# A change to a kernel

A Trainium2 kernel in raw Bass. Each change is traced through the code before it is run; then its result is given, and at the end why.

## The inputs

From the reference program:

~~~python
kernel_name = 'mk_gnn_preln_d4_gnn_r8_1a58f6'
~~~

The reference program's inputs, by name, type and shape:

~~~text
x: float32 [1250, 512]
src: int32 [40000]
dst: int32 [40000]
edge_attr_20: float32 [40000, 20]
edge_attr_4: float32 [40000, 4]
edge_type_32: int32 [40000]
edge_weight: float32 [40000]
edge_weight1: float32 [40000, 1]
L0_gnn_bases: float32 [8, 512, 512]
L0_gnn_w_comp: float32 [32, 8]
L0_gnn_h_bias: float32 [512]
L1_gnn_W1: float32 [512, 512]
L1_gnn_b1: float32 [512]
L1_gnn_W2: float32 [512, 512]
L1_gnn_b2: float32 [512]
L2_gnn_w_in2f_s: float32 [128, 32]
L2_gnn_w_in2f_v: float32 [128, 32]
L2_gnn_W1: float32 [20, 32]
L2_gnn_b1: float32 [32]
L2_gnn_W2: float32 [32, 192]
L2_gnn_b2: float32 [192]
L2_gnn_w_f2o1_s: float32 [64, 128]
L2_gnn_w_f2o1_v: float32 [64, 128]
L2_gnn_w_f2o2_s: float32 [128, 128]
L2_gnn_w_f2o2_v: float32 [128, 128]
L3_gnn_label: int32 [1]
L3_gnn_W1_l: float32 [512, 512]
L3_gnn_W1_r: float32 [512, 512]
L3_gnn_b1: float32 [512]
L3_gnn_W2_l: float32 [512, 512]
L3_gnn_W2_r: float32 [512, 512]
L3_gnn_b2: float32 [512]
~~~

## The kernel

This version passes the check below. Parts that the changes do not touch are left out, as marked.

~~~python
import concourse.bass as bass
from concourse import mybir
from contextlib import ExitStack
P = 128
NODES, FEAT, EDGES = 1250, 512, 40000
BLOCKS = -(-NODES // P)
LAST = NODES - (BLOCKS - 1) * P
HALF = BLOCKS // 2
KIN = FEAT // P
CHUNKS = 320
REAL_CHUNKS = -(-EDGES // P)
TAIL = EDGES - (REAL_CHUNKS - 1) * P
BASES, RELS = 8, 32
WIN = 12
WINDOWS = -(-NODES // WIN)
DSTP = WINDOWS * WIN + 4
AWIN = WIN * BLOCKS
HOTW = max(P, AWIN)
SPREAD = BASES * WIN
FULL_QUADS = REAL_CHUNKS // 4
REST = REAL_CHUNKS - 4 * FULL_QUADS
RING = 8
QUAD = 4
PAIRS = 3
LAPS = REAL_CHUNKS // (4 * RING)
ATTS = 4
STEPS = 81
PLACES = STEPS * QUAD
RADIALS = -(-STEPS // QUAD)
SLOTS = RADIALS * QUAD * QUAD * P
ROW = 32
ZROW = 128
FILLS = 21
YCOL, RCUT, DSTC, SRCC = 20, 24, 25, 26
RAD, HID = 20, 32
MSG = 256
PADDST = 4096
LOG2 = 0.6931471805599453
IS3 = 3.0 ** -0.5
EPS = 1e-5
NEAR = 31
RING_H = 4
GROUPS = [(0, 3 * P), (3 * P, 6 * P), (6 * P, NODES)]
TURNED = KIN * len(GROUPS)
UPPER_FIRST = [9, 5, 6, 7, 8, 0, 1, 2, 3, 4]
ADJ_ORDER = [9, 0, 5, 1, 6, 2, 7, 3, 8, 4]
ETS = 8
SLICES = CHUNKS // QUAD // ETS
NEAR_CHUNKS, SELF = 94, 8
SOON, SOON_BLOCKS, SOON_CHUNKS = 4, 5, 215
DONE_BY = [106, 148, 180, 207, 231]
JOINS = [0, 20, 26, 52, 52, 84, 84, 84, 84, 84]
BANKS = [4, 5, 6, 3, 4, 0, 1, 2, 3, 4]
PACK = 1 << 16
OFFSET = 1 << 24
assert EDGES // P + BLOCKS <= PLACES
assert (EDGES - (SELF * BLOCKS - 1) * P) // P + BLOCKS <= STEPS * (QUAD - 1) and SELF * BLOCKS <= STEPS
def rows(n):
    return P if n < BLOCKS - 1 else LAST
class Count:
    def __init__(self):
        self.n = 0
    def up(self):
        self.n = self.n + 1
        return 1
def graph_layers(nc, src, dst, dst_next, etype, norm, attr, x, bases, w_comp, h_bias, g_w1, g_b1, g_w2, g_b2,
# ... lines 67 to 71 left out
    ALU, ACT = mybir.AluOpType, mybir.ActivationFunctionType
    h_rows = nc.dram_tensor("h_rows", (NODES, FEAT), f32).ap()
    x1_rows = nc.dram_tensor("x1_rows", (HALF * P, FEAT), f32).ap()
    slots = nc.dram_tensor("slots", (SLOTS, ROW), f32).ap()
    u_rows = nc.dram_tensor("u_rows", (NODES, P), f32).ap()
    u_soon = nc.dram_tensor("u_soon", (SOON_BLOCKS * P, P), f32).ap()
    ctx = ExitStack()
    with ctx:
        def sb(scope, name, shape, dt):
            return scope.enter_context(nc.sbuf_tensor(name, shape, dt))
        def sem(name):
            return ctx.enter_context(nc.semaphore(name))
# ... lines 84 to 190 left out
        py = sb(late, "py", [P, 2, QUAD, 2 * HID], f32)
# ... lines 192 to 204 left out
        b_b = sb(late, "b_b", [P, FEAT], f32)
        ws_t = sb(late, "ws_t", [P, HID], f32)
        wv_t = sb(late, "wv_t", [P, HID], f32)
        sb(late, "spare_3", [P, PLACES], f32)
        shared = ExitStack()
# ... lines 210 to 239 left out
        ssp = flat[:, 8 * P:14 * P].rearrange("p (a j n) -> p a j n", a=2, j=3)
        sv_t = at[:, :, :, :, :].rearrange("p a s c w -> p a s (c w)")
        u_out = agg[:, BLOCKS * P:2 * BLOCKS * P].rearrange("p (n f) -> p n f", f=P)
        w1_t = [xt[:, 0, :], xt[:, 1, :], z[:, 3, 4, 0:FEAT], z[:, 3, 5, 0:FEAT]]
        ps_all = ctx.enter_context(nc.psum_tensor("ps", [P, 8, 512], f32))
        ps = [ps_all[:, i, :] for i in range(8)]
        acc = ps_all[:, 3:8, :].rearrange("p i n -> p (i n)")
        def semaphores(names):
            return [sem(n) for n in names.split()]
        ld_tab, ld_wc, ld_bias, st_h, st_zero, ld_w12, st_u, ld_mp, ld_mq, ld_x1 = semaphores(
            "ld_tab ld_wc ld_bias st_h st_zero ld_w12 st_u ld_mp ld_mq ld_x1")
        st_soon = sem("st_soon")
        ld_x = semaphores("ld_xp0 ld_xp1 ld_xp2 ld_xp3 ld_xp4")
        ld_et, ld_norm, row_ok, sel_ok, et_ok, et_pe, wc_ok, wc_up, wc_low = semaphores(
            "ld_et ld_norm row_ok sel_ok et_ok et_pe wc_ok wc_up wc_low")
        ld_base = semaphores("ld_base0 ld_base1 ld_base2 ld_base3")
        ld_xl, ld_xz, ld_xh, st_x = semaphores("ld_xl ld_xz ld_xh st_x")
        ld_att, st_att = semaphores("ld_att0 ld_att1 ld_att2 ld_att3"), semaphores("st_att0 st_att1 st_att2 st_att3")
        ld_at = semaphores("ld_at0 ld_at1")
        st_o = semaphores("st_o0 st_o1")
        gathered = [sem(f"gathered{i}") for i in range(RING)]
        u_in = [sem(f"u_in{i}") for i in range(RING)]
        const, zero_ok, cnt_in, hit_ok, g_o, ga_o, z_zero, z_zero_a, et_hot, win_out, win_pe, cnt_pe, coef_pe, coef_ok, fit_ok = semaphores(
            "const zero_ok cnt_in hit_ok g_o ga_o z_zero z_zero_a et_hot win_out win_pe cnt_pe coef_pe coef_ok fit_ok")
        src_ok, hot_abs, hot_src = semaphores("src_ok hot_abs hot_src")
        ln_stat, ln_std, ln_rs, ln_h = semaphores("ln_stat ln_std ln_rs ln_h")
        idx_ok, spread_ok, z_pe, z_add = semaphores("idx_ok spread_ok z_pe z_add")
        edges_done = sem("edges_done")
        in_ok, rank_pe, rank_ok, cnt_zero = semaphores("in_ok rank_pe rank_ok cnt_zero")
        hot_ok, a_pe, a_add, ga_pe, cnt_done = semaphores(
            "hot_ok a_pe a_add ga_pe cnt_done")
        tile_pe, half_pe, o_free, o_done, att_ok = semaphores(
            "tile_pe half_pe o_free o_done att_ok")
        adj_act, adj_ok, deg_pe, deg_ok, deg_sq, dis_ok, bias_ok, low_ok = semaphores(
            "adj_act adj_ok deg_pe deg_ok deg_sq dis_ok bias_ok low_ok")
        h_row, tr_pe, ht_ok, lin_pe, hi_ok, agg_pe, pr_pe, out_ok = semaphores(
            "h_row tr_pe ht_ok lin_pe hi_ok agg_pe pr_pe out_ok")
        u_pe, u_ev, t_pe, t_act, h_pe, h_act, h_ok, w_pe, y_ok, p_ok, v_ok, m_ok, m_pe, agg_ok, pre_ok = semaphores(
            "u_pe u_ev t_pe t_act h_pe h_act h_ok w_pe y_ok p_ok v_ok m_ok m_pe agg_ok pre_ok")
        q_t, q_ev, q_o, q_act, q_ok, q_pe, q_x = semaphores("q_t q_ev q_o q_act q_ok q_pe q_x")
        dve_o, act_o = semaphores("dve_o act_o")
        at_free, near_pe, near_ev, node_pe, node_ok = semaphores("at_free near_pe near_ev node_pe node_ok")
        ld_w1, ld_mu, ld_w3, ld_next, split_ok = semaphores("ld_w1 ld_mu ld_w3 ld_next split_ok")
        TURN = (5, 4)
        HT = [0, BLOCKS, BLOCKS + TURNED, 2 * BLOCKS + TURNED, 3 * BLOCKS + TURNED, 3 * BLOCKS + 2 * TURNED]
        AGG = [0, TURNED, TURNED + BLOCKS, 2 * TURNED + BLOCKS, 2 * TURNED + 2 * BLOCKS]
        def ht_of(q):
            return q if q < BLOCKS else q + TURNED
        OCT = 2 * QUAD
        OCTS = REAL_CHUNKS // OCT
        LAST_ORDER = [HALF - 1, 0, 1, 2, 3]
        RANK_QUAD, SLOT_QUAD, SLOT_STEPS = 2, 2 + 2 * BLOCKS, 13
        CLEARED = BLOCKS * DSTP // 4
        TILES = BASES * KIN
        EARLY, LOWER, UPPER = JOINS[3], JOINS[HALF], JOINS[HALF] + TILES
        BASE_CHUNK, PER_CHUNK = 4 * (SLOT_QUAD + 4) + 4, (21, 50)
        COUNT_FROM = 8
        assert JOINS[1] + TILES == EARLY and LOWER == EARLY + TILES and REAL_CHUNKS == OCTS * OCT + 1
        def tile_of(s):
            return s % TILES if s < LOWER else s - LOWER
        def users(s):
            return [n for n in range(BLOCKS) if JOINS[n] <= s < JOINS[n] + TILES]
        ORDERED = [(s, n) for s in range(UPPER - KIN) for n in users(s)]
        EARLY_N = len([s for s, n in ORDERED if s < EARLY])
        COUNTED = len(ORDERED) - EARLY_N - COUNT_FROM
        def counted(i):
            there = max(0, min(REAL_CHUNKS, (i + 1 - COUNT_FROM) * REAL_CHUNKS // COUNTED))
            return there if there == REAL_CHUNKS else there // QUAD * QUAD
        def due(c):
            return max(0, min(EARLY_N, (c + 1 - BASE_CHUNK) * PER_CHUNK[0] // PER_CHUNK[1]))
        def tile_end(s):
            return len([1 for t, n in ORDERED if t <= s]) - EARLY_N - 1
        LOW_OCT, LOW_APART = counted(tile_end(LOWER + 6)) // OCT + 1, 5
        assert LOW_OCT * OCT + 3 * HALF * LOW_APART < REAL_CHUNKS - 2 * OCT
        assert all(due(DONE_BY[n]) <= ORDERED.index((JOINS[n], n)) for n in range(HALF - 2))
        REAL_QUADS = -(-REAL_CHUNKS // QUAD)
        ATT_DONE = [16 * len([t for t in range(REAL_CHUNKS) if t // QUAD % ATTS == slot]) for slot in range(ATTS)]
        def steps(eng, n, first, last, body, skip=0):
            for i in range(skip, first):
                body(i)
            with eng.Fori(first, n - last) as i:
                body(i)
            for i in range(n - last, n):
                body(i)
        def valid(st):
            return not isinstance(st, int) or 0 <= st < STEPS
        def at_step(st):
            return st, st // QUAD, st % 2, st % 8
        def u_ring(st):
            return u_first if isinstance(st, int) and st < RING else u
        def message_steps(eng, body):
            for st in range(8):
                body(*at_step(st))
            with eng.Fori(1, STEPS // 8) as i:
                for s8 in range(8):
                    body(i * 8 + s8, i * 2 + s8 // QUAD, s8 % 2, s8)
            for st in range(STEPS // 8 * 8, STEPS):
                body(st, st // QUAD, st % 2, st % 8)
        def more(r):
            return not isinstance(r, int) or r < RADIALS
        def loaded(r, rpar):
            return (r - rpar) * 8 + 16
        def lap16(st, s):
            return 2 * (st - s) + 16 * (s // 8) + 16
        def lap_u(st, s, columns):
            return 2 * columns * (st - s) + 16 * columns
        def in_reg(eng, value):
            return value if isinstance(value, int) else eng.to_reg(value)
        def after(eng, s, value):
            if not isinstance(value, int) or value > 0:
                eng.wait_ge(s, value)
        block = ctx.enter_context(nc.Block())
        @block.sync
        def _(sp):
# ... lines 354 to 380 left out
            def attributes(g, slot, lap):
                after(sp, st_att[slot], 16 * QUAD * lap)
                sp.dma_start(att_of[slot], attr[:, bass.ds(g * QUAD, QUAD), :]).then_inc(ld_att[slot], 16)
            def attribute_lap(i):
                for slot in range(ATTS):
                    attributes(ATTS * i + slot, slot, i)
# ... lines 387 to 392 left out
            def sorted_quad(qn, par):
                if not isinstance(qn, int) or qn >= 2:
                    sp.wait_ge(at_free, qn - 1)
                    sp.wait_ge(t_pe, qn - 1)
                    sp.wait_ge(y_ok, qn - 1)
                sp.dma_start(at[:, par, :, :, :].rearrange("p s c w -> p (s c w)"),
                             slots[bass.ds(qn * QUAD * QUAD * P, QUAD * QUAD * P), :].rearrange(
                                 "(p t) w -> p (t w)", p=P)).then_inc(ld_at[par], 16)
            for qn in range(2):
                sorted_quad(qn, qn)
            def sorted_pair(i):
                for par in range(2):
                    sorted_quad(2 * i + par, par)
            steps(sp, RADIALS // 2, 1, 0, sorted_pair, skip=1)
            sorted_quad(RADIALS - 1, 0)
            sp.wait_ge(u_ev, BLOCKS)
            sp.dma_start(os_t[0:2 * HID, :], m_os).then_inc(ld_mq, 16)
            for i in range(2):
                sp.dma_start(ov_t[2 * HID * i:2 * HID * (i + 1), :], m_ov).then_inc(ld_mq, 16)
            sp.dma_start(qs_t, m_qs).then_inc(ld_mq, 16)
            sp.dma_start(qv_t, m_qv).then_inc(ld_mq, 16)
# ... lines 414 to 429 left out
        def _(act):
            def normed_rows(k, i, n, src_t, to):
                r = rows(n)
                act.wait_ge(ln_rs, BLOCKS * k + i + 1)
                return nc.scalar.activation(to, src_t[0:r, n, :], ACT.Relu, bias=nmr[0:r, n:n + 1], scale=rstd[0:r, n:n + 1])
            def std_of(k, i, n):
                r = rows(n)
                act.wait_ge(ln_stat, BLOCKS * k + i + 1)
                nc.scalar.activation(std[0:r, n:n + 1], mv[0:r, n, 1:2], ACT.Sqrt, bias=epsb[0:r, :]).then_inc(ln_std, 1)
            def row_slot(q, n):
                after(act, tr_pe, q - RING_H + 1)
                return hr[0:rows(n), q % RING_H, :]
            def evacuate_transposed(q, n):
                r = rows(n)
                act.wait_ge(tr_pe, q + 1)
                nc.scalar.activation(ht[:, :, n * P:n * P + r],
                                     ps[TURN[q % 2]][:, :].rearrange("p (k c) -> p k c", k=KIN)[:, :, 0:r], ACT.Copy)\
                    .then_inc(ht_ok, 1)
            def upper_part(p, n, scale=1.0):
                r = rows(n)
                act.wait_ge(lin_pe, p + 1)
                nc.scalar.activation(hs[0:r, n, :], ps[6 + p % 2][0:r, :], ACT.Copy, scale=scale).then_inc(hi_ok, 1)
            def spread_by_node(lap, banks):
                act.wait_ge(node_pe, lap + 1)
                for j, bank in enumerate(banks):
                    a, b = j * 4 * P, min((j + 1) * 4 * P, NODES)
                    last = nc.scalar.activation(by_node[:, a:b], ps[bank][:, 0:b - a], ACT.Copy)
                last.then_inc(node_ok, 1)
            def turned(lap, to, function):
                for i in range(TURNED):
                    k, (a, b) = i % KIN, GROUPS[i // KIN]
                    act.wait_ge(out_ok, AGG[lap] + i + 1)
                    nc.scalar.activation(to[:, k, a:b], low[:, i % 2, 0:b - a], function, bias=b_a[:, k:k + 1]).then_inc(ht_ok, 1)
            act.wait_ge(const, 1)
            def clear(to, n):
                nc.scalar.activation(to, epsb[:, :].to_broadcast([P, n]), ACT.Copy, scale=0.0).then_inc(z_zero_a, 1)
            clear(zk[3][:, BLOCKS * FEAT:BASES * DSTP], BASES * DSTP - BLOCKS * FEAT)
            clear(zk[2][:, 0:BASES * DSTP // 2], BASES * DSTP // 2)
            for n in range(BLOCKS + 1):
                if n < BLOCKS:
                    std_of(0, n, n)
                if n == 1:
                    act.wait_ge(ld_wc, 16 * QUAD)
                    nc.scalar.activation(wc_part[:, 0, :], wc_blk[:, :], ACT.Copy).then_inc(wc_up, 1)
                if n:
                    normed_rows(0, n - 1, n - 1, x_in, x_in[0:rows(n - 1), n - 1, :]).then_inc(ln_h, 1)
                if n == 1:
                    act.wait_ge(wc_low, 1)
                    nc.scalar.activation(wc_part[:, 1, :], wc_blk[:, :], ACT.Copy).then_inc(wc_up, 1)
            clear(zk[2][:, BASES * DSTP // 2:], BASES * DSTP // 2)
            act.wait_ge(st_h, 16 * BLOCKS)
            clear(x_in.rearrange("p n f -> p (n f)"), BLOCKS * FEAT)
            nc.scalar.activation(zero_t, epsb[:, :].to_broadcast([P, ZROW]), ACT.Copy, scale=0.0).then_inc(zero_ok, 1)
            def base_tile(t):
                k, b = tile_of(t) % KIN, tile_of(t) // KIN
                if t >= KIN:
                    act.wait_ge(tile_pe, t - KIN + 1)
                act.dma_start(base_t[:, k, :], bases[b, k * P:(k + 1) * P, :]).then_inc(ld_base[k], 16)
            def take_block(m):
                if m < HALF - 1:
                    act.wait_ge(half_pe, m + 1)
                else:
                    act.wait_ge(tile_pe, LOWER)
                nc.scalar.activation(x_low[m], ps[BANKS[m]].rearrange("p (a n) -> p a n", a=KIN), ACT.Copy).then_inc(o_free, 1)
                act.dma_start(x_add[m], x[m * P:(m + 1) * P, :].rearrange("p (a n) -> p a n", a=KIN)).then_inc(ld_xl, 16)
            def source_pair(p):
                if p >= PAIRS:
                    act.wait_ge(a_pe, (p - PAIRS) // 2 + 1)
                for c in range(2):
                    last = nc.scalar.activation(hot_s[:, p % PAIRS, c, :], iota_a[:, 0:P], ACT.Abs,
                                                bias=src_neg[:, 2 * p + c:2 * p + c + 1])
                last.then_inc(hot_abs, 1)
                act.wait_ge(hot_abs, p + 1)
                nc.scalar.activation(hot_s[:, p % PAIRS, :, :], hot_s[:, p % PAIRS, :, :], ACT.Relu, bias=1.0, scale=-1.0)\
                    .then_inc(hot_src, 1)
# ... lines 505 to 545 left out
            for i in range(BLOCKS + 4):
# ... lines 547 to 553 left out
                if 5 <= i < BLOCKS:
                    act.wait_ge(o_done, BLOCKS)
                    s = UPPER_FIRST[i - HALF]
                    nc.scalar.activation(adj[:, s, :], cnt[:, s, 0:NODES], ACT.Copy).then_inc(adj_act, 1)
                if i == BLOCKS + 2:
                    spread_by_node(0, (0, 1, 2))
# ... lines 560 to 574 left out
            for c in range(QUAD):
                h = slice(HID * c, HID * (c + 1))
                act.dma_start(w1_blk[HID * c:HID * c + RAD, h], m_w1).then_inc(ld_mp, 16)
                act.dma_start(w2_blk[h, P * c:P * (c + 1)], m_w2).then_inc(ld_mp, 16)
                act.dma_start(b1_c[h, :], m_b1).then_inc(ld_mp, 16)
# ... lines 580 to 585 left out
            def radial(st, r, par, s8):
                if more(r + 1) and s8 % QUAD == 2:
                    act.wait_ge(near_pe, 2 * (r + 1) + 1)
                    nc.scalar.activation(at_t[:, :], ps[2][:, :], ACT.Abs, bias=row_neg[:, :]).then_inc(act_o, 1)
                    act.wait_ge(act_o, 3 * (r + 1) + 3)
                    nc.scalar.activation(hot_u[:, :], at_t[:, :], ACT.Relu, bias=1.0, scale=-1.0).then_inc(near_ev, 1)
                if more(r + 1) and s8 % QUAD == 3:
                    half = (s8 // QUAD + 1) % 2 * QUAD
# ... lines 594 to 607 left out
                if more(r + 1) and s8 % QUAD == 0:
                    act.wait_ge(t_pe, r + 2)
                    after(act, h_pe, r + 1)
                    nc.scalar.activation(at_t[:, :], ps[2][:, :], ACT.Copy).then_inc(t_act, 1)
                if more(r + 1) and s8 % QUAD == 1:
                    act.wait_ge(h_pe, r + 2)
# ... lines 614 to 616 left out
                    act.wait_ge(act_o, 3 * (r + 1) + 1)
                    nc.scalar.activation(soft[:, 0, :], soft[:, 0, :], ACT.Exp, scale=-1.0).then_inc(act_o, 1)
                    act.wait_ge(act_o, 3 * (r + 1) + 2)
                    nc.scalar.activation(soft[:, 0, :], soft[:, 0, :], ACT.Ln, bias=1.0).then_inc(h_act, 1)
            scale_b = P ** -0.5
            for n in range(BLOCKS + 2):
                if n < BLOCKS:
# ... lines 624 to 626 left out
                    act.wait_ge(deg_sq, n + 2)
                    nc.scalar.activation(rstd[0:r, n:n + 1], std[0:r, n:n + 1], ACT.Exp, scale=-0.5).then_inc(ln_std, 1)
                    normed_rows(2, n, n, xs, row_slot(BLOCKS + n, n)).then_inc(h_row, 1)
                if 1 <= n < BLOCKS + 1:
                    evacuate_transposed(BLOCKS + n - 1, n - 1)
                if n >= 2:
                    m = n - 2
                    r = rows(m)
                    act.wait_ge(u_pe, m + 1)
                    nc.scalar.activation(u_out[0:r, m, :], ps[6 + m % 2][0:r, 0:P], ACT.Copy, scale=scale_b)\
                        .then_inc(u_ev, 1)
                    act.wait_ge(u_ev, m + 1)
# ... lines 639 to 648 left out
            for i in range(0, HALF, 2):
                nc.scalar.activation(agg[:, i * 512:(i + 1) * 512], ps[3 + i], ACT.Copy).then_inc(agg_ok, 1)
            act.wait_ge(ld_mq, 16 * 5)
            scale_f = (2 * HID) ** -0.5
            n_o = Count()
            n_o.n = 3 * RADIALS
            for n in range(-2, BLOCKS + 4):
                if n + 2 < BLOCKS:
                    m = n + 2
                    r = rows(m)
                    act.wait_ge(q_t, m + 1)
                    after(act, q_o, m - 1)
                    nc.scalar.activation(agg_t[:, m % 2, :, 0:r],
                                         ps[0][:, 0:2 * P].rearrange("p (j n) -> p j n", j=2)[:, :, 0:r], ACT.Copy)\
                        .then_inc(q_ev, 1)
                if 0 <= n - 1 < BLOCKS:
                    m = n - 1
                    r = rows(m)
                    act.wait_ge(ln_stat, 3 * BLOCKS + m + 1)
                    nc.scalar.activation(std[0:r, m:m + 1], mv[0:r, m, 1:2], ACT.Ln, bias=epsb[0:r, :])\
                        .then_inc(act_o, n_o.up())
                    act.wait_ge(act_o, n_o.n)
                    nc.scalar.activation(rstd[0:r, m:m + 1], std[0:r, m:m + 1], ACT.Exp, scale=-0.5).then_inc(ln_std, 1)
                if 0 <= n + 1 < BLOCKS:
                    m = n + 1
                    r = rows(m)
                    act.wait_ge(q_o, m + 1)
                    after(act, q_pe, m - 1)
                    nc.scalar.activation(ssp[:, m % 2, 0, 0:r], ps[1][:, 0:r], ACT.Abs, scale=scale_f)\
                        .then_inc(act_o, n_o.up())
                    nc.scalar.activation(ssp[:, m % 2, 2, 0:r], ps[1][:, 0:r], ACT.Relu, scale=scale_f)
                    for c in range(3):
                        nc.scalar.activation(sv_t[:, m % 2, c + 1, 0:r],
                                             ps[1 if c % 2 else 2][:, (c + 1) * P:(c + 1) * P + r],
                                             ACT.Copy, scale=scale_f)
                    act.wait_ge(act_o, n_o.n)
                    nc.scalar.activation(ssp[:, m % 2, 1, 0:r], ssp[:, m % 2, 0, 0:r], ACT.Exp, scale=-1.0)\
                        .then_inc(act_o, n_o.up())
                    act.wait_ge(act_o, n_o.n)
                    nc.scalar.activation(ssp[:, m % 2, 0, 0:r], ssp[:, m % 2, 1, 0:r], ACT.Ln, bias=1.0).then_inc(q_act, 1)
                if 0 <= n - 1 < BLOCKS:
                    m = n - 1
                    normed_rows(3, m, m, xs, row_slot(2 * BLOCKS + m, m)).then_inc(h_row, 1)
                if 0 <= n - 2 < BLOCKS:
                    evacuate_transposed(2 * BLOCKS + n - 2, n - 2)
                if 0 <= n - 4 < BLOCKS:
                    upper_part(2 * BLOCKS + n - 4, n - 4)
            spread_by_node(1, (4, 5, 1))
            act.wait_ge(ld_w3, 64)
            turned(2, ht2, ACT.Tanh)
            for n in range(BLOCKS):
                upper_part(3 * BLOCKS + n, n)
        @block.gpsimd
        def _(pool):
            nc.gpsimd.iota(pid_i[:, 0:1], pattern=[[0, 1]], base=0, channel_multiplier=1)
            nc.gpsimd.iota(pid[:, :], pattern=[[0, 1]], base=0, channel_multiplier=1,
                           allow_small_or_imprecise_dtypes=True)
            nc.gpsimd.iota(col_id, pattern=[[1, P]], base=0, channel_multiplier=0,
                           allow_small_or_imprecise_dtypes=True)
# ... lines 708 to 725 left out
            def copy_indices(at_chunk, par):
                nc.gpsimd.tensor_copy(idx[:, par, :], src_i[:, bass.ds(at_chunk, 2 * RING)]).then_inc(idx_ok, 1)
# ... lines 728 to 743 left out
            def rest_of_program(skip):
                pool.wait_ge(rank_ok, 1)
                pool.wait_ge(st_zero, 16 * FILLS)
                def copy_slots(chunk, turn_of):
                    nc.gpsimd.tensor_copy(idx_s[:, turn_of, :], slot_i[:, bass.ds(chunk, QUAD * QUAD)]).then_inc(att_ok, 1)
                def scatter_lap(i, turn_of, chunks=2 * OCT):
# ... lines 750 to 752 left out
                    for c in range(chunks):
                        slot, r = c // QUAD, P if chunks == 2 * OCT or c < chunks - 1 else TAIL
                        if c % QUAD == 0:
                            loaded = in_reg(pool, i * 16 + 16)
# ... lines 757 to 823 left out
        def _(pe):
# ... lines 825 to 830 left out
            def spread_types(i):
                j, half = i // 2, i % 2
                mm(ps[3 + half][:, :], et_sel[:, j, :, :].rearrange("p q r -> p (q r)"), et_b[:, half * 4 * P:(half + 1) * 4 * P],
                   start=True, stop=True).then_inc(et_pe, 1)
# ... lines 835 to 857 left out
            def add_edges(bank, h_slot, s_of):
                for k in range(KIN):
                    last = mm(bank[:, k * SPREAD:(k + 1) * SPREAD], gath[:, h_slot, k * P:(k + 1) * P],
                              s_of.rearrange("p b d -> p (b d)"), start=True, stop=True)
                return last
            def edge_chunk(c):
                if c % QUAD == 0:
                    pe.wait_ge(spread_ok, c // QUAD + 1)
                pe.wait_ge(gathered[c % RING], 16 * (c // RING) + 16)
                if c >= QUAD:
                    pe.wait_ge(z_add, c - QUAD + 2)
                add_edges(ps[c % QUAD], c % RING, spread[:, c // QUAD % 2, c % QUAD, :, :]).then_inc(z_pe, 1)
            def rank(k):
                if k == 0:
                    mm(ps[7][:, 0:1], ones[0:1, :], fit_f[:, :], start=True, stop=True)
                pe.wait_ge(in_ok, k + 1)
                mm(ps[5][:, 0:CHUNKS], below[:, :], in_blk, start=True, stop=True)
                mm(ps[6][:, 0:CHUNKS], ones_b[:, :], in_blk, start=True, stop=True).then_inc(rank_pe, 1)
            def product_of(t, n):
                k, b = tile_of(t) % KIN, tile_of(t) // KIN
                return mm(ps[BANKS[n]][0:rows(n), :], z[:, k, b, n * P:n * P + rows(n)], base_t[:, k, :],
                          start=(t == JOINS[n]), stop=(t == JOINS[n] + TILES - 1))
            def base_product(i, in_order):
# ... lines 881 to 883 left out
                if t == JOINS[n]:
# ... lines 885 to 890 left out
                    if n >= HALF - 1:
                        pe.wait_ge(o_free, 1 if n == HALF - 1 else n - HALF + 1)
                last = product_of(t, n)
                if n == users(t)[-1]:
# ... lines 895 to 913 left out
            def layers(upper, lower, graph, near):
                def transpose_rows(q, n, vectors=False):
                    r = rows(n)
                    pe.wait_ge(h_row, q + 1)
                    after(pe, ht_ok, ht_of(q) - 1)
                    bank, h = ps[TURN[q % 2]], hr[0:r, q % RING_H, :]
                    for k in range(KIN):
                        part = h[:, k - 1 + P:FEAT:3] if vectors and k else h[:, k * P:(k + 1) * P]
                        last = nc.tensor.transpose(bank[:, k * P:k * P + r], part, ident[0:r, 0:r])
                    last.then_inc(tr_pe, 1)
                def product(p, turned, n, w, ht=ht):
                    r = rows(n)
                    pe.wait_ge(ht_ok, turned)
                    after(pe, split_ok, p - 1)
                    for k in range(KIN):
                        last = mm(ps[6 + p % 2][0:r, :], ht[:, k, n * P:n * P + r], w[k], start=(k == 0), stop=(k == KIN - 1))
                    last.then_inc(lin_pe, 1)
                def aggregate(lap, n, bank, order=range(BLOCKS)):
                    r = rows(n)
                    for i, s in enumerate(order):
                        if n == 0:
                            if lap == 0:
                                pe.wait_ge(adj_ok, i + 1)
                            pe.wait_ge(split_ok, lap * BLOCKS + (UPPER_FIRST.index(s) if lap == 0 else i) + 1)
                        for part in (upper, lower):
                            last = mm(bank[0:r, :], graph[0:rows(s), s, n * P:n * P + r], part[0:rows(s), s, :],
                                      start=(i == 0 and part is upper), stop=(i == BLOCKS - 1 and part is lower))
                    last.then_inc(agg_pe, 1)
                def aggregate_turned(lap, i, bank, order=range(BLOCKS)):
                    k, (a, b) = i % KIN, GROUPS[i // KIN]
                    for j, s in enumerate(order):
                        if i == 0:
                            if lap == 0:
                                pe.wait_ge(adj_ok, j + 1)
                            pe.wait_ge(split_ok, lap * BLOCKS + (UPPER_FIRST.index(s) if lap == 0 else j) + 1)
                        for part in (upper, lower):
                            last = mm(bank[:, 0:b - a], part[0:rows(s), s, k * P:(k + 1) * P], graph[0:rows(s), s, a:b],
                                      start=(j == 0 and part is upper), stop=(j == BLOCKS - 1 and part is lower))
                    last.then_inc(agg_pe, 1)
                def by_node_rows(column, banks):
                    for n in range(BLOCKS):
                        r, a = rows(n), n % 4 * P
                        last = mm(ps[banks[n // 4]][:, a:a + r], column[0:r, n:n + 1].broadcast_to([r, P]), ident[0:r, 0:r],
                                  start=True, stop=True)
                    last.then_inc(node_pe, 1)
                def group_done(layer, n):
                    return HT[layer] + KIN * ([n * P < b for a, b in GROUPS].index(True) + 1)
                def weight(t):
                    return [t[:, k, :] for k in range(KIN)]
# ... lines 963 to 985 left out
                def u_product(n):
                    r = rows(n)
                    pe.wait_ge(ht_ok, HT[2] + n + 1)
                    if n == 0:
                        pe.wait_ge(split_ok, 2 * BLOCKS)
                    after(pe, u_ev, n - 1)
                    for j in range(4):
                        last = mm(ps[6 + n % 2][0:r, j * HID:(j + 1) * HID], ht[:, j, n * P:n * P + r],
                                  (ws_t if j == 0 else wv_t)[:, :], start=True, stop=True)
                    last.then_inc(u_pe, 1)
                def load_places(ap):
                    return nc.values_load_multi_w_load_instructions(
                        ap, engines=[mybir.EngineType.PE], min_val=0, max_val=MSG * (BLOCKS - 1),
                        skip_runtime_bounds_check_because="counted on the chip")[1]
                def message(st, r, par, s8):
# ... lines 1001 to 1037 left out
                    if valid(st):
                        if near:
                            own = min(st // SELF, BLOCKS - 1) * MSG if isinstance(st, int) else (st - s8) * (MSG // SELF)
                            place = [own] + list(load_places(seg_i[0:1, bass.ds(st * QUAD + 1, QUAD - 1)]))
                        else:
                            place = load_places(seg_i[0:1, bass.ds(st * QUAD, QUAD)])
                        pe.wait_ge(m_ok, st + 1)
# ... lines 1045 to 1064 left out
                pe.wait_ge(u_ev, BLOCKS)
                for i in range(3, 8):
                    mm(ps[i], ones_b[0:1, :], agg[0:1, 0:256].bitcast(bf16), start=True, stop=False)
                message_steps(pe, message)
                for i in range(3, 8):
                    last = mm(ps[i], ones_b[0:1, :], agg[0:1, 0:256].bitcast(bf16), start=False, stop=True)
                last.then_inc(m_pe, 1)
                pe.wait_ge(ld_mq, 16 * 5)
                pe.wait_ge(agg_ok, HALF)
                pe.wait_ge(q_x, 1)
                for n in range(-2, BLOCKS + 3):
                    if n + 2 < BLOCKS:
                        m = n + 2
                        r = rows(m)
                        after(pe, q_ev, m)
                        for j in range(2):
                            last = nc.tensor.transpose(ps[0][:, j * P:j * P + r],
                                                       agg[0:r, m * MSG + j * P:m * MSG + (j + 1) * P], ident[0:r, 0:r])
                        last.then_inc(q_t, 1)
                    if 0 <= n + 1 < BLOCKS:
                        m = n + 1
                        r = rows(m)
                        pe.wait_ge(q_ev, m + 1)
                        after(pe, q_act, m)
                        mm(ps[1][:, 0:r], os_t[0:2 * HID, :], agg_t[0:2 * HID, m % 2, 0, 0:r], start=True, stop=True)
                        for c in (1, 0, 2):
                            h = slice(2 * HID * (1 - c % 2), 2 * HID * (2 - c % 2))
                            last = mm(ps[1 if c % 2 else 2][:, (c + 1) * P:(c + 1) * P + r], ov_t[h, :],
                                      agg_t[h, m % 2, (c + 1) // 2, 0:r], start=True, stop=True)
                        last.then_inc(q_o, 1)
                    if 0 <= n < BLOCKS:
                        r = rows(n)
                        pe.wait_ge(q_ok, n + 1)
                        after(pe, q_x, n + 1)
                        mm(ps[3][0:r, 0:P], sv_t[:, n % 2, 0, 0:r], qs_t, start=True, stop=True)
                        for c in range(3):
                            last = mm(ps[3][0:r, (c + 1) * P:(c + 2) * P], sv_t[:, n % 2, c + 1, 0:r], qv_t,
                                      start=True, stop=True)
                        last.then_inc(q_pe, 1)
                    if 0 <= n - 2 < BLOCKS:
                        transpose_rows(2 * BLOCKS + n - 2, n - 2)
                    if n == 3:
                        pe.wait_ge(ld_w3, 64)
                    if 0 <= n - 3 < BLOCKS:
                        product(2 * BLOCKS + n - 3, HT[3] + n - 2, n - 3, weight(wa))
                by_node_rows(inv, (4, 5, 1))
                pe.wait_ge(adj_ok, BLOCKS + 1)
                pe.wait_ge(q_x, BLOCKS + 1)
                for i in range(TURNED):
                    k, (a, b) = i % KIN, GROUPS[i // KIN]
                    if i == 1:
                        pe.wait_ge(node_ok, 2)
                    after(pe, out_ok, AGG[2] + i - 1)
                    aggregate_turned(2, i, ps[i % 2])
                    for c in range(KIN):
                        last = mm(ps[2 + i % 2][:, 0:b - a], wb[:, c, k * P:(k + 1) * P], ht[:, c, a:b],
                                  start=(c == 0), stop=(c == KIN - 1))
                    last.then_inc(pr_pe, 1)
# ... lines 1123 to 1147 left out
            def degrees():
                pe.wait_ge(cnt_done, 4)
                for n in range(BLOCKS):
                    r = rows(n)
                    part_of, a = deg_part[n // HALF], n % HALF * P
                    last = mm(ps[7][0:r, n:n + 1], part_of[:, a:a + r], ones[:, 0:1], start=True, stop=True)
                last.then_inc(deg_pe, 1)
            def base_products(in_order, between):
                for i in range(EARLY_N, len(ORDERED)):
                    base_product(i, in_order)
                    between(i - EARLY_N)
                for j in LAST_ORDER:
                    if j == LAST_ORDER[-1]:
                        degrees()
                    for k in range(KIN):
                        if j == LAST_ORDER[0]:
                            pe.wait_ge(ld_base[k], 16 * (UPPER // KIN))
                        last = product_of(UPPER - KIN + k, HALF + j)
                    last.then_inc(half_pe, 1)
            def counts_behind(i):
                for t in range(counted(i - 1), counted(i)):
                    count(t)
# ... lines 1170 to 1185 left out
        def _(dve):
# ... lines 1187 to 1190 left out
                def stats(i):
                    if i < BLOCKS:
                        n = order[i]
                        ready(n)
                        v.bn_stats(stat6[0:rows(n), n, :], src_t[0:rows(n), n, :]).then_inc(dve_o, n_v.up())
                        at_stat[i] = n_v.n
                    if 1 <= i < BLOCKS + 1:
                        n, r = order[i - 1], rows(order[i - 1])
                        dve.wait_ge(dve_o, at_stat[i - 1])
                        v.bn_aggr(mv[0:r, n, :], stat6[0:r, n, :]).then_inc(ln_stat, 1)
# ... lines 1201 to 1260 left out
            def split_weights():
                dve.wait_ge(wc_up, 1)
                v.tensor_tensor(wc_blk[:, :], wc_blk[:, :], wc_part[:, 0, :], ALU.subtract).then_inc(wc_low, 1)
            def split_rest():
                dve.wait_ge(wc_low, 1)
                dve.wait_ge(wc_up, 2)
                v.tensor_tensor(wc_part[:, 2, :], wc_blk[:, :], wc_part[:, 1, :], ALU.subtract).then_inc(wc_ok, 1)
                dve.wait_ge(ld_norm, 16)
# ... lines 1269 to 1322 left out
            def load4(ap, most):
                return nc.values_load_multi_w_load_instructions(
                    ap, engines=[mybir.EngineType.DVE], min_val=0, max_val=most,
                    skip_runtime_bounds_check_because="clamped or counted on the chip")[1]
            def make_hit(g, par):
                v.tensor_tensor(hit[:, par, :, :], iota_w[:, 0:WIN].unsqueeze(1).broadcast_to([P, QUAD, WIN]),
                                offs[:, bass.ds(g * QUAD, QUAD)].unsqueeze(2).broadcast_to([P, QUAD, WIN]),
                                ALU.is_equal).then_inc(hit_ok, 1)
            def make_spread(g, par):
                dve.wait_ge(hit_ok, g + 1)
                v.tensor_tensor(spread[:, par, :, :, :],
                                hit[:, par, :, :].unsqueeze(2).broadcast_to([P, QUAD, BASES, WIN]),
                                coef[:, bass.ds(g * QUAD, QUAD), :].unsqueeze(3).broadcast_to([P, QUAD, BASES, WIN]),
                                ALU.mult).then_inc(spread_ok, 1)
            def add_chunk(t, bank, w):
                dve.wait_ge(z_pe, t + 1)
                dve.wait_ge(z_add, t + 1)
                zw = z[:, :, :, bass.ds(w, WIN)]
                v.tensor_tensor(zw, zw, bank[:, 0:KIN * SPREAD].rearrange("p (k b d) -> p k b d", k=KIN, b=BASES), ALU.add)\
                    .then_inc(z_add, 1)
            def add_quad(g, par, further, chunks=QUAD, beside_chunk=None):
                w = load4(win_i[0:1, bass.ds(g * QUAD, QUAD)], DSTP - WIN)
                for q in range(chunks):
                    if q == 3 and further:
                        dve.wait_ge(z_pe, g * QUAD + QUAD)
                        make_spread(g + 2, par)
                    add_chunk(g * QUAD + q, ps[q], w[q])
                    if q == 0 and further:
                        make_hit(g + 2, par)
                    if beside_chunk:
                        beside_chunk(g * QUAD + q)
            nth, chunk, third = run_sum.bitcast(i32), place.bitcast(i32), sort_t[:, 5 * CHUNKS:6 * CHUNKS].bitcast(i32)
            def rank_begin(i):
                if i == 0:
                    v.memset(start_k[:, 0:1], -float(OFFSET))
                    v.tensor_scalar(blk_i, src_i[:, :], 7, None, ALU.logical_shift_right).then_inc(dve_o, n_v.up())
                if i == 1:
                    dve.wait_ge(dve_o, n_v.n)
                    v.tensor_copy(blk_f, blk_i).then_inc(dve_o, n_v.up())
                if i == 2:
                    dve.wait_ge(dve_o, n_v.n)
                    v.memset(blk_f[:, REAL_CHUNKS:CHUNKS], -1.0)
                    v.memset(blk_f[TAIL:P, REAL_CHUNKS - 1:REAL_CHUNKS], -1.0)
                    v.memset(slot_f, 0.0).then_inc(dve_o, n_v.up())
# ... lines 1367 to 1431 left out
            def ranks_beside(c):
                rank_begin(c - QUAD)
                k, i = divmod(c - QUAD * RANK_QUAD, 2 * QUAD)
                if 0 <= k < BLOCKS:
                    rank_step(k, i)
                if c >= QUAD * SLOT_QUAD:
                    slot_step(c - QUAD * SLOT_QUAD)
            def all_ranks():
                for i in range(3):
                    rank_begin(i)
                for k in range(BLOCKS):
                    for i in range(2 * QUAD):
                        rank_step(k, i)
                for i in range(SLOT_STEPS):
                    slot_step(i)
# ... lines 1447 to 1491 left out
            def make_hot(t):
                return v.tensor_scalar(hot_d[:, t % QUAD, 0:AWIN], iota_a[:, 0:AWIN], acol[:, bass.ds(t, 1)], None, ALU.is_equal)
# ... lines 1494 to 1525 left out
            def sum_blocks():
                dve.wait_ge(tile_pe, UPPER - KIN)
                v.tensor_tensor(cnt_sum[:, :, :], cnt[:, 0:HALF, 0:NODES], cnt[:, HALF:BLOCKS, 0:NODES], ALU.add).then_inc(cnt_done, 1)
                dve.wait_ge(cnt_done, 1)
                v.tensor_tensor(cnt_sum[:, 0:2, :], cnt_sum[:, 0:2, :], cnt_sum[:, 2:4, :], ALU.add).then_inc(cnt_done, 1)
                dve.wait_ge(cnt_done, 2)
                v.tensor_tensor(cnt_sum[:, 0, :], cnt_sum[:, 0, :], cnt_sum[:, 1, :], ALU.add).then_inc(cnt_done, 1)
                dve.wait_ge(cnt_done, 3)
                for i, (a, b) in enumerate(((0, HALF * P), (HALF * P, NODES))):
                    last = v.tensor_tensor(deg_part[i], cnt_sum[:, 0, a:b], cnt_sum[:, 4, a:b], ALU.add)
                last.then_inc(cnt_done, 1)
            shared_waits = n_v.n
            def layers(graph, near):
                n_v.n = shared_waits
                def lower_part(p, n, scale=None):
                    r = rows(n)
                    bank, up = ps[6 + p % 2][0:r, :], hs[0:r, n, :].bitcast(f32)
                    dve.wait_ge(hi_ok, p + 1)
                    if scale is None:
                        v.tensor_tensor(hl[0:r, n, :], bank, up, ALU.subtract).then_inc(split_ok, 1)
                    else:
                        v.scalar_tensor_tensor(hl[0:r, n, :], bank, scale, up, ALU.mult, ALU.subtract).then_inc(split_ok, 1)
                def scaled(n):
                    return dis[0:rows(n), n:n + 1]
# ... lines 1550 to 1552 left out
                def degrees():
                    dve.wait_ge(deg_pe, 1)
                    v.tensor_copy(deg[:, 0:BLOCKS - 1], ps[7][:, 0:BLOCKS - 1])
                    v.tensor_copy(deg[0:LAST, BLOCKS - 1:BLOCKS], ps[7][0:LAST, BLOCKS - 1:BLOCKS]).then_inc(deg_ok, 1)
                    dve.wait_ge(deg_ok, 1)
                    v.tensor_scalar(inv[:, :], deg[:, :], 1.0, None, ALU.max).then_inc(dve_o, n_v.up())
                    dve.wait_ge(dve_o, n_v.n)
                    v.reciprocal(inv[:, :], inv[:, :])
                def taken(n):
                    r = rows(n)
                    if n >= HALF:
                        dve.wait_ge(half_pe, HALF + UPPER_FIRST.index(n))
                        v.tensor_tensor(xs[0:r, n, :], ps[n - HALF][0:r, :], x_high[n - HALF][0:r, :], ALU.add)\
                            .then_inc(o_done, 1)
                        dve.wait_ge(o_done, HALF + UPPER_FIRST.index(n) + 1)
                    else:
                        dve.wait_ge(ld_x1, 16)
                def early_lower(i):
                    if i == 3:
                        degrees()
                    if i == 7:
                        dve.wait_ge(deg_sq, 1)
                        v.reciprocal(dis[:, :], dis[:, :]).then_inc(dis_ok, 1)
                        dve.wait_ge(dis_ok, 1)
                    if i >= 8:
                        lower_part(i - 8, UPPER_FIRST[i - 8], scaled(UPPER_FIRST[i - 8]))
# ... lines 1579 to 1596 left out
                def add_bias(read):
                    dve.wait_ge(h_row, read)
                    for n in range(BLOCKS):
                        r = rows(n)
                        last = v.tensor_tensor(xs[0:r, n, :], xs[0:r, n, :], b_b[0:r, :], ALU.add)
                    last.then_inc(dve_o, n_v.up())
                    dve.wait_ge(dve_o, n_v.n)
# ... lines 1604 to 1633 left out
                def second(n):
                    r = rows(n)
                    dve.wait_ge(agg_pe, AGG[1] + n + 1)
                    v.scalar_tensor_tensor(xs[0:r, n, :], ps[(3, 0, 1)[n % 3]][0:r, :], scaled(n), xs[0:r, n, :],
                                           ALU.mult, ALU.add).then_inc(out_ok, 1)
                    dve.wait_ge(out_ok, AGG[1] + n + 1)
                def slot_words(rpar, a, b):
                    return at[:, rpar, :, :, :].rearrange("p s c w -> p (s c) w")[:, :, a:b]
                def messages(st, r, par, s8):
# ... lines 1643 to 1651 left out
                    if near:
                        dve.wait_ge(near_ev, 2 * (r + 1))
                    dve.wait_ge(u_in[s8], lap_u(st, s8, QUAD - 1 if near else QUAD))
                    v.tensor_tensor(vy[:, :, :, :], uv, y, ALU.mult).then_inc(v_ok, 1)
                    after(dve, m_pe, st - 1)
# ... lines 1657 to 1664 left out
                    v.tensor_tensor(v_sum[:, :, :], v_sum[:, :, :], vy[:, :, 2, :], ALU.add).then_inc(v_ok, 1)
                    v.tensor_tensor(sw[:, :, :], w[:, :, 3 * HID:P], us, ALU.mult).then_inc(v_ok, 1)
                    v.tensor_tensor(msg[:, par, :, 0:HID], py[:, par, :, 0:HID], us, ALU.mult)
                    dve.wait_ge(v_ok, st * 4 + 3)
                    v.tensor_tensor(msg[:, par, :, HID:2 * HID], w[:, :, 2 * HID:3 * HID], v_sum[:, :, :], ALU.mult)
                    dve.wait_ge(v_ok, st * 4 + 4)
                    v.tensor_tensor(out_v[:, :, :, 0:HID], sw[:, :, :].unsqueeze(2).broadcast_to([P, QUAD, 3, HID]), y,
                                    ALU.mult).then_inc(m_ok, 1)
                def message(st, r, par, s8):
# ... lines 1674 to 1719 left out
                    dve.wait_ge(ln_std, 2 * BLOCKS + n + 1)
                    v.scalar_tensor_tensor(nmr[0:r, n:n + 1], mv[0:r, n, 0:1], -1.0, rstd[0:r, n:n + 1],
                                           ALU.mult, ALU.mult).then_inc(ln_rs, 1)
                    if n == 4:
                        dve.wait_ge(u_ev, 1)
                        v.tensor_copy(u_near[:, 0, :], u_out[:, 0, :]).then_inc(pre_ok, 1)
                        dve.wait_ge(pre_ok, 3)
                        v.tensor_tensor(u_left[:, 0:P], u_out[:, 0, :], u_near[:, 0, :], ALU.subtract).then_inc(dve_o, n_v.up())
                        dve.wait_ge(dve_o, n_v.n)
                        v.tensor_copy(u_near[:, 1, :], u_left[:, 0:P]).then_inc(dve_o, n_v.up())
                        dve.wait_ge(dve_o, n_v.n)
                        v.tensor_tensor(u_near[:, 2, :], u_left[:, 0:P], u_near[:, 1, :], ALU.subtract).then_inc(pre_ok, 1)
                message(*at_step(-4))
                message(*at_step(-1))
                for n in range(BLOCKS):
                    diag = graph[0:rows(n), n, n * P:n * P + rows(n)]
                    last = v.tensor_tensor(diag, diag.bitcast(f32), ident[0:rows(n), 0:rows(n)], ALU.subtract)
                last.then_inc(adj_ok, 1)
                message_steps(dve, message)
                dve.wait_ge(m_pe, STEPS + 1)
                for i in range(1, HALF, 2):
                    v.tensor_copy(agg[:, i * 512:(i + 1) * 512], ps[3 + i]).then_inc(agg_ok, 1)
                dve.wait_ge(ld_mq, 16 * 5)
                v.tensor_scalar(os_t[HID:2 * HID, :], os_t[HID:2 * HID, :], IS3, None, ALU.mult).then_inc(q_x, 1)
                for n in range(-1, BLOCKS + 4):
                    if 0 <= n - 1 < BLOCKS:
                        m, r = n - 1, rows(n - 1)
                        dve.wait_ge(ln_std, 3 * BLOCKS + m + 1)
                        v.scalar_tensor_tensor(nmr[0:r, m:m + 1], mv[0:r, m, 0:1], -1.0, rstd[0:r, m:m + 1],
                                               ALU.mult, ALU.mult).then_inc(ln_rs, 1)
                    if n + 1 < BLOCKS:
                        m, r = n + 1, rows(n + 1)
                        dve.wait_ge(q_act, m + 1)
                        after(dve, q_pe, m - 1)
                        v.scalar_tensor_tensor(sv_t[:, m % 2, 0, 0:r], ssp[:, m % 2, 0, 0:r], -LOG2, ssp[:, m % 2, 2, 0:r],
                                               ALU.add, ALU.add).then_inc(q_ok, 1)
                    if 0 <= n < BLOCKS:
                        r = rows(n)
                        dve.wait_ge(q_pe, n + 1)
                        v.scalar_tensor_tensor(xs[0:r, n, 0:P], ps[3][0:r, 0:P], P ** -0.5, xs[0:r, n, 0:P],
                                               ALU.mult, ALU.add)
                        xv = xs[0:r, n, P:FEAT].rearrange("p (d c) -> p c d", c=3)
                        v.scalar_tensor_tensor(xv, ps[3][0:r, P:FEAT].rearrange("p (c d) -> p c d", c=3), P ** -0.5, xv,
                                               ALU.mult, ALU.add).then_inc(q_x, 1)
                        dve.wait_ge(q_x, n + 2)
                        v.bn_stats(stat6[0:r, n, :], xs[0:r, n, :]).then_inc(dve_o, n_v.up())
                        dve.wait_ge(dve_o, n_v.n)
                        v.bn_aggr(mv[0:r, n, :], stat6[0:r, n, :]).then_inc(ln_stat, 1)
                    if 0 <= n - 4 < BLOCKS:
                        lower_part(2 * BLOCKS + n - 4, n - 4)
# ... lines 1770 to 1772 left out
                for i in range(TURNED):
                    a, b = GROUPS[i // KIN]
                    dve.wait_ge(agg_pe, AGG[2] + i + 1)
                    after(dve, ht_ok, HT[4] + i - 1 if i >= 2 else 0)
                    v.tensor_tensor(low[:, i % 2, 0:b - a], ps[i % 2][:, 0:b - a], by_node[:, a:b], ALU.mult)\
                        .then_inc(dve_o, n_v.up())
# ... lines 1779 to 1837 left out
def kernel(x, src, dst, edge_attr_20, edge_attr_4, edge_type_32, edge_weight, edge_weight1, L0_gnn_bases, L0_gnn_w_comp,
# ... lines 1839 to 1844 left out
    def by_chunks(a, fill=0):
        a = np.asarray(a).reshape(EDGES, -1)
        pad = np.full((CHUNKS * P - EDGES, a.shape[1]), fill, a.dtype)
        return np.concatenate([a, pad]).reshape(CHUNKS, P, -1).transpose(1, 0, 2)
# ... lines 1849 to 1869 left out
    for name, a in arrays.items():
        a = np.ascontiguousarray(a)
        ins[f"in_{name}_dram"] = a
        args[name] = nc.dram_tensor(f"in_{name}_dram", a.shape, mybir.dt.from_np(a.dtype), kind="ExternalInput").ap()
    args["out"] = nc.dram_tensor("out_0_dram", (NODES, FEAT), mybir.dt.float32, kind="ExternalOutput").ap()
# ... lines 1875 to 1878 left out
~~~

## The check

Each version is built for the chip and then run in the instruction-level simulator with its race detector on. The run must end, and the outputs must be finite and agree with the reference within bounds. A version can fail by a data race, a semaphore race, a deadlock, NaN or inf, wrong values, a read of memory that it has not written, or a refusal by the build. The simulator fills memory that was never written with NaN and refuses most reads of bytes that still belong to an earlier tile.

## Change 1, to the kernel above

~~~diff
--- before.py
+++ after.py
@@ -276,7 +276,7 @@
             "h_row tr_pe ht_ok lin_pe hi_ok agg_pe pr_pe out_ok")
         u_pe, u_ev, t_pe, t_act, h_pe, h_act, h_ok, w_pe, y_ok, p_ok, v_ok, m_ok, m_pe, agg_ok, pre_ok = semaphores(
             "u_pe u_ev t_pe t_act h_pe h_act h_ok w_pe y_ok p_ok v_ok m_ok m_pe agg_ok pre_ok")
-        q_t, q_ev, q_o, q_act, q_ok, q_pe, q_x = semaphores("q_t q_ev q_o q_act q_ok q_pe q_x")
+        q_t, q_ev, q_o, q_act, q_ok, q_pe, q_x, q_vec = semaphores("q_t q_ev q_o q_act q_ok q_pe q_x q_vec")
         dve_o, act_o = semaphores("dve_o act_o")
         at_free, near_pe, near_ev, node_pe, node_ok = semaphores("at_free near_pe near_ev node_pe node_ok")
         ld_w1, ld_mu, ld_w3, ld_next, split_ok = semaphores("ld_w1 ld_mu ld_w3 ld_next split_ok")
@@ -677,10 +677,6 @@
                     nc.scalar.activation(ssp[:, m % 2, 0, 0:r], ps[1][:, 0:r], ACT.Abs, scale=scale_f)\
                         .then_inc(act_o, n_o.up())
                     nc.scalar.activation(ssp[:, m % 2, 2, 0:r], ps[1][:, 0:r], ACT.Relu, scale=scale_f)
-                    for c in range(3):
-                        nc.scalar.activation(sv_t[:, m % 2, c + 1, 0:r],
-                                             ps[1 if c % 2 else 2][:, (c + 1) * P:(c + 1) * P + r],
-                                             ACT.Copy, scale=scale_f)
                     act.wait_ge(act_o, n_o.n)
                     nc.scalar.activation(ssp[:, m % 2, 1, 0:r], ssp[:, m % 2, 0, 0:r], ACT.Exp, scale=-1.0)\
                         .then_inc(act_o, n_o.up())
@@ -1086,6 +1082,7 @@
                         r = rows(m)
                         pe.wait_ge(q_ev, m + 1)
                         after(pe, q_act, m)
+                        after(pe, q_vec, m)
                         mm(ps[1][:, 0:r], os_t[0:2 * HID, :], agg_t[0:2 * HID, m % 2, 0, 0:r], start=True, stop=True)
                         for c in (1, 0, 2):
                             h = slice(2 * HID * (1 - c % 2), 2 * HID * (2 - c % 2))
@@ -1095,6 +1092,7 @@
                     if 0 <= n < BLOCKS:
                         r = rows(n)
                         pe.wait_ge(q_ok, n + 1)
+                        pe.wait_ge(q_vec, n + 1)
                         after(pe, q_x, n + 1)
                         mm(ps[3][0:r, 0:P], sv_t[:, n % 2, 0, 0:r], qs_t, start=True, stop=True)
                         for c in range(3):
@@ -1741,7 +1739,16 @@
                     v.tensor_copy(agg[:, i * 512:(i + 1) * 512], ps[3 + i]).then_inc(agg_ok, 1)
                 dve.wait_ge(ld_mq, 16 * 5)
                 v.tensor_scalar(os_t[HID:2 * HID, :], os_t[HID:2 * HID, :], IS3, None, ALU.mult).then_inc(q_x, 1)
+                scale_f = (2 * HID) ** -0.5
                 for n in range(-1, BLOCKS + 4):
+                    if n + 1 < BLOCKS:
+                        m, r = n + 1, rows(n + 1)
+                        dve.wait_ge(q_o, m + 1)
+                        after(dve, q_pe, m - 1)
+                        for c in range(3):
+                            last = v.tensor_scalar(sv_t[:, m % 2, c + 1, 0:r], ps[1 if c % 2 else 2][:, (c + 1) * P:(c + 1) * P + r],
+                                                   scale_f, None, ALU.mult)
+                        last.then_inc(q_vec, 1)
                     if 0 <= n - 1 < BLOCKS:
                         m, r = n - 1, rows(n - 1)
                         dve.wait_ge(ln_std, 3 * BLOCKS + m + 1)
~~~

### Trace

1. Hunks in order.
   - Hunk 1 adds a semaphore `q_vec`.
   - Hunk 2 removes three ScalarE copies, `ps[1 if c % 2 else 2]` into `sv_t[:, m % 2, c + 1, 0:r]`.
   - Hunk 3 adds `after(pe, q_vec, m)` before the writes of `ps[1]` and `ps[2]` for block m.
   - Hunk 4 adds `pe.wait_ge(q_vec, n + 1)` before the reads of `sv_t` into `ps[3]`.
   - Hunk 5 defines `scale_f` in the VectorE code and adds waits on `q_o` and `q_pe`, three `v.tensor_scalar` from `ps[2]`, `ps[1]`, `ps[2]` into `sv_t` slots 1, 2, 3, and an increment of `q_vec`.

2. Is the new name sound? The printed unpackings hold roughly 150 semaphores, with some left-out lines able to add more; the machine has 256, of which some are reserved. The change adds one more. Only VectorE increments `q_vec`, by 1 per block, so blocks m = 0..9 take it to 10. The waits are monotone thresholds from one engine's increments, and nothing printed clears it. No semaphore race is visible here.

3. Are the operands legal? Each new instruction has one PSUM tensor input, an immediate scale, and an SBUF output. VectorE may read PSUM and write SBUF. It already writes slot 0 of the same `sv_t` with `scalar_tensor_tensor`, and `v.tensor_scalar(..., IS3, None, ALU.mult)` already has this call form. Source and destination shapes are both `[128, r]`, r = 128, or 98 for the last block. `scale_f` is `64 ** -0.5` = 0.125, equal to the ScalarE constant, so the values agree.

4. Who writes the PSUM bytes before the first read? PE for m = 0 runs at n = -1: it writes `ps[1]` columns 0:128 and 256:384, and `ps[2]` columns 128:256 and 384:512, then `last.then_inc(q_o, 1)`. The Trainium skill states that matmuls complete in program order, so `q_o` = 1 covers all four. VectorE waits `q_o >= m + 1` = 1. The producer order holds.

5. Can PE overwrite the banks while VectorE still reads? For m = 1, PE now waits `q_act >= 1` and `q_vec >= 1`; for m = 5, both at 5; for m = 9, both at 9. After the last block, PE at n = 9 waits `q_ok >= 10` and `q_vec >= 10` before it goes on to `by_node_rows(inv, (4, 5, 1))`. The writes of the banks follow both readers.

6. Is `sv_t` safe in its two parities? At m = 2 VectorE rewrites parity 0 after `after(dve, q_pe, 1)`, which is set once PE has used block 0. At m = 9 it waits 8, so block 7 has been read. PE's read for block n waits `q_vec >= n + 1`. The increment sits on the third scale; VectorE's queue is strict FIFO, the three outputs are disjoint, and the increment is attached to an engine instruction. `sv_t` aliases `at`. The first write follows `q_o >= 1`, which follows PE's `pe.wait_ge(agg_ok, HALF)`, and thus the end of the message work on PE, ScalarE and VectorE. Some message lines are left out, but no printed read of `at` comes later.

7. Could the moved wait form a cycle? At VectorE n = -1, it waits `q_o >= 1`. PE needs `q_x >= 1`, incremented before this loop, and `q_ev >= 1`, from ScalarE at n = -2. PE then meets `q_act >= 0` and `q_vec >= 0`, skipped by `after`.
   At n = 0, VectorE waits `q_o >= 2`; PE needs `q_ev >= 2`, `q_act >= 1`, `q_vec >= 1`, all from earlier trips.
   At n = 4, VectorE waits `q_o >= 6` and `q_pe >= 4`. PE reaches its sixth `q_o` at its own n = 4, after trip 3, where it asked `q_ok >= 4`, `q_vec >= 4`, `q_x >= 4`: VectorE trip 2 supplies the last. PE's `h_row` at trip 3 is for block 1 and needs `ln_rs` from VectorE trip 2.
   At n = 8, `q_o >= 10` and `q_pe >= 8` are met likewise. No new edge points forward in trips, so the loops advance.

8. Which waits left with the removed block? None; the `q_o` and `q_pe` waits above it still guard Abs and Relu. `q_act` formerly implied that all five ScalarE reads had finished. Its remaining meaning covers Abs and Relu, while `q_vec` covers the others. The Exp still waits `act_o` for Abs.

9. What runs beside the new reads? ScalarE, after `act.wait_ge(q_o, m + 1)`, reads `ps[1][:, 0:r]` twice, for Abs and Relu. VectorE, after the same `dve.wait_ge(q_o, m + 1)`, reads `ps[2]`, then `ps[1][:, 256:256 + r]`, then `ps[2]`. The question is whether anything orders VectorE's c = 1 read against ScalarE's two reads. The printed VectorE block has only `q_o` and `q_pe` waits before it, and `dve.wait_ge(q_act, m + 1)` comes later, before slot 0. ScalarE waits on no `q_vec` at all. Before the change all these reads were on one engine.

10. Does a read beside a read matter? The columns are disjoint, 0:128 against 256:384, yet both lie in bank 1 and in all four quadrants. The Trainium skill's PSUM page says that ScalarE and VectorE reading one bank in the same quadrant together collide, reads against reads included and at disjoint columns too; the colliding readers mostly get wrong data. Different banks would be clean, so c = 0 and c = 2 on `ps[2]` are not at issue.

11. Can they meet in time? By the skill's errata-adjusted cycle table, a 128-column PSUM to SBUF operation costs about (172 + 128) / 1.2 = 250 ns on ScalarE and (120 + 128) / 0.96 = 258 ns on VectorE. If both start at `q_o` = 1, Abs covers 0 to 250 and Relu about 250 to 500; VectorE's c = 1 read covers about 258 to 516. Relu and c = 1 then overlap on bank 1. Later trips may be offset by other waits, but no semaphore separates them: at m = 0, m = 5 and m = 9 alike the pair is unordered.

12. Weighing: deadlock, stale `sv_t`, overwritten banks and operand rules close by the lines above. What remains is an unordered ScalarE and VectorE pair on `ps[1]` in every block, a bank conflict by the skill's rule. The doubt is whether the check's detector counts two reads of disjoint columns; if it does not, the change should give correct values. The likelier forecast is a PSUM bank conflict, first possible at m = 0 between Relu and the c = 1 scale.

Verdict before the run: it fails with a data race (chance of passing: 42 in 100).

### Result

The version failed with a data race.

~~~text
PsumBankConflict: PSUM bank conflict (core 0): Activation READ(ps) and the earlier DVE READ(ps) both use PSUM bank 1, partitions 0-31, and nothing orders them: the earlier instruction is DVE instruction #2352 and engine Activation is only synchronized with DVE instructions through #2350.
Prior Instruction I-18897 : DVE TensorScalarPtr out=[dt.float32@at_set+256:[[1024, 128], [1, 128]]] in=[dt.float32@ps_set+768:[[4096, 128], [1, 128]], 0.125] op0=AluOpType.mult reverse0=False op1=AluOpType.bypass reverse1=False apply_transpose=False is_tensor_scalar_addr=False is_scalar_tensor_tensor=False is_tensor_tensor_scan=False negate_second_output=False 
Current Instruction I-1974 : ACT Activation wait:S[q_o]>=1 out=[dt.float32@flat_set+1024:[[1792, 128], [1, 128]]] in=[dt.float32@ps_set+512:[[4096, 128], [1, 128]], 0, 0.125, 0] func=ActivationFunctionType.Abs  update:S[act_o]++1
~~~

## Trying a fix

Steps 9 to 11 found this fault. At m = 0, `ps_set+768` is the `c = 1` scale on VectorE, `ps_set+512` the Abs, both in bank 1. A repair can order them; waiting on `q_act` only before `c = 1`, taken last, leaves the `ps[2]` scales free.

~~~diff
--- before.py
+++ after.py
@@ -1746,5 +1746,7 @@
                         dve.wait_ge(q_o, m + 1)
                         after(dve, q_pe, m - 1)
-                        for c in range(3):
+                        for c in (0, 2, 1):
+                            if c == 1:
+                                dve.wait_ge(q_act, m + 1)
                             last = v.tensor_scalar(sv_t[:, m % 2, c + 1, 0:r], ps[1 if c % 2 else 2][:, (c + 1) * P:(c + 1) * P + r],
                                                    scale_f, None, ALU.mult)
~~~

`q_act` rises on Ln, behind Abs and Relu in ScalarE's queue, so both precede the `c = 1` read; the next Abs follows `q_vec` through PE's `q_o`. The new risk is a cycle, but ScalarE reaches that Ln before it needs `ln_rs` of the same VectorE trip, and its `ln_stat` comes from the trip before. `q_vec` still rises on the last scale. Only a conflict in left-out lines seems able to fail it. Chance of passing: 92 in 100.

The patched version passed the check.

The patch cures the fault: the `c = 1` read now follows Abs and Relu, and all three scales stay on VectorE. The passing run bears this out in the simulator; the patched version was not run on a chip. It also orders that scale after ScalarE's Exp and Ln, which read no PSUM but do not come after `q_act`'s increment; an increment of a separate semaphore on Relu would order the pair too, but was not run.

## Why change 1 failed

The deciding rule is the Trainium skill's PSUM rule: two engines may not be at one bank and quadrant together, two reads at disjoint columns included. Before the change ScalarE's single queue held all these reads apart. By the skill's measurements a real overlap on the chip raises `PSUM_COLLISION` and mostly returns wrong data; whether these two reads overlap there was not run.

The trace in hindsight. The forecast was right. Steps 9 and 10 decided it, and they hold.

Step 12 is false in "first possible at m = 0 between Relu and the c = 1 scale": the reported pair is Abs and that scale, and Abs is just as unordered. Step 11 picked Relu from estimated durations, while the message goes by missing order.

The result settles step 12's doubt whether two reads of disjoint columns are reported: they are. Step 6 touches left-out message lines but does not carry the verdict. No second fault showed once the patched version was run.

To carry over. When some reads of a PSUM bank move to another engine, check by bank and quadrant, reads included, whether a chain of semaphores orders them against every access that stays on another engine; a common producer semaphore puts neither before the other.
